# A change to a kernel

A Trainium2 kernel in raw Bass. Each change is traced through the code before it is run; then its result is given, and at the end why.

## The inputs

From the reference program:

~~~python
kernel_name = 'mk_conv_attn_hybrid_d2_conv_nhwc768_r4_42ea50'
~~~

The reference program's inputs, by name, type and shape:

~~~text
x: float32 [8, 16, 16, 192]
L0_conv_n1_w: float32 [192]
L0_conv_n1_b: float32 [192]
L0_conv_qkv_w: float32 [192, 576]
L0_conv_qkv_b: float32 [576]
L0_conv_proj_w: float32 [192, 192]
L0_conv_proj_b: float32 [192]
L0_conv_rel_pos_h: float32 [27, 16]
L0_conv_rel_pos_w: float32 [27, 16]
L0_conv_n2_w: float32 [192]
L0_conv_n2_b: float32 [192]
L0_conv_lin1_w: float32 [192, 768]
L0_conv_lin1_b: float32 [768]
L0_conv_lin2_w: float32 [768, 192]
L0_conv_lin2_b: float32 [192]
L1_attn_W_qkv: float32 [192, 576]
L1_attn_b_qkv: float32 [576]
L1_attn_W_out: float32 [192, 192]
L1_attn_b_out: float32 [192]
L1_ffn_phi: float32 [4, 256, 192]
L1_ffn_w1: float32 [4, 192, 768]
L1_ffn_b1: float32 [4, 768]
L1_ffn_w2: float32 [4, 768, 192]
L1_ffn_b2: float32 [4, 192]
~~~

## The kernel

This version passes the check below. Parts that the changes do not touch are left out, as marked.

~~~python
from contextlib import ExitStack
import concourse.bass as bass
from concourse import mybir
P = 128
F32 = mybir.dt.float32
F32R = mybir.dt.float32r
BF16 = mybir.dt.bfloat16
ALU = mybir.AluOpType
ACT = mybir.ActivationFunctionType
AX = mybir.AxisListType
B, H, W, D = 8, 16, 16, 192
T = H * W
TT = T // P
PAIRS = B // 2
NT = 2 * TT
N = NT * P
R1 = D - P
MLP = 4 * D
MC = MLP // P
WS, NH, HD = 14, 12, 16
G, HG = 3, 4
# ... lines 22 to 34 left out
AH, AD = 3, 64
NE, NS = 4, 256
ST = NE * NS // P
CQ, CK, CV = 0, G * P, 2 * G * P
CL1 = CV + D
CA = CL1 + MLP
CAV = CA + 3 * P
CPHI = CA + 3 * D
# ... lines 43 to 55 left out
def build(nc, x, xe, wall0, wall1, rel, wp, w2a, w2e, bias_cols, bias_rows, b2r, c_ident, c_keys,
          c_border, c_mask, out):
    with ExitStack() as ctx:
        def sb(name, shape, dt=F32):
            return ctx.enter_context(nc.sbuf_tensor(name, shape, dt))
        def sem(name):
            return ctx.enter_context(nc.semaphore(name))
        xres = sb("xres", [P, B * TT, D])
        ws = sb("ws", [P, 4, CW1], F32R)
        with nc.sbuf_tensor("room", [P, 4 * (WALL - CW1)], F32) as room:
            pass
        wx = sb("wx", [P, 4, WALL - CW1], F32R)
        xs = sb("xs", [P, 3, N + P + 4 * QT], F32R)
        ident = sb("ident", [P, P])
        wproj = sb("wproj", [P, 2, 2, D])
        bcol = sb("bcol", [P, 48])
        brow = sb("brow", [P, 2, D])
        stage = sb("stage", [P, 2, CHUNK])
        st6 = sb("st6", [P, NT + 1, 6])
        mv = sb("mv", [P, NT + 1, 2])
        rstd = sb("rstd", [P, NT + 1])
        mhalf = sb("mhalf", [P, NT + 1])
        xn = sb("xn", [P, NT + 1, 256])
        xt = sb("xt", [P, 2, N + P])
        nm = sb("nm", [P, 2, HG])
        rs = sb("rs", [P, 2, HG])
        cnm = nm.rearrange("p a b -> p (a b)").rearrange("p (a b) -> p a b", b=2)
        AREA = 16640
        area = sb("area", [P, AREA])
        ps = ctx.enter_context(nc.psum_tensor("ps", [P, 8, 512], F32))
        def views(spec):
            got, at = [], 0
            for shape in spec:
                size = 1
                for n in shape:
                    size *= n
                v = area[:, at:at + size]
                if len(shape) == 2:
                    v = v.rearrange("p (a b) -> p a b", b=shape[1])
                elif len(shape) == 3:
                    v = v.rearrange("p (a b c) -> p a b c", b=shape[1], c=shape[2])
                elif len(shape) == 4:
                    v = v.rearrange("p (a b c d) -> p a b c d", b=shape[1], c=shape[2], d=shape[3])
                got.append(v)
                at += size
            assert at <= AREA, at
            return got
        (qs, qb, ka, kae, pp, pt, xedge) = views([
            (2 * HP, T), (2 * HP, EREAL), (HP, 2, T), (HP, 2, EKEYS), (2, 2 * UH, EKEYS), (2, 2, 512), (D,)])
        ve = room[:, 0:NT * HP * VB].rearrange("p (t a c) -> p t a c", a=HP, c=VB)
        vee = room[:, NT * HP * VB:(NT + 3) * HP * VB].rearrange("p (t a c) -> p t a c", a=HP, c=VB)
        den = room[:, (NT + 3) * HP * VB:(NT + 3) * HP * VB + 2 * N].rearrange("p (u n) -> p u n", u=2)
        at = (NT + 3) * HP * VB + 2 * N
        relt = room[:, at:at + 2 * W * P].rearrange("p (a b) -> p a b", b=P)
        first = pp.rearrange("p a b c -> p (a b c)")[:, 0:2 * QKV].rearrange("p (k c) -> p k c", k=2)
        kc, kec = pt[:, 0, 1, 0:T], pt[:, 1, 0, 0:EKEYS]
# ... lines 112 to 124 stand in the diff
        ld_x, ld_w, ld_c, ld_l2, ld_w2, ld_p, ld_e, ld_q, ld_r = (
            sem(n) for n in ("ld_x", "ld_w", "ld_c", "ld_l2", "ld_w2", "ld_p", "ld_e", "ld_q", "ld_r"))
        setup_dve, setup_pool, setup_act, dve_own, pool_own = (
            sem(n) for n in ("setup_dve", "setup_pool", "setup_act", "dve_own", "pool_own"))
        w_split, q_hi, q_lo = (
            sem(n) for n in ("w_split", "q_hi", "q_lo"))
        ln_mv, ln_rstd, ln_xn, ln_tr, ln_tr_e, ln_xt, ln_xt_e, ln_hi, ln_split = (
            sem(n) for n in ("ln_mv", "ln_rstd", "ln_xn", "ln_tr", "ln_tr_e", "ln_xt", "ln_xt_e", "ln_hi", "ln_split"))
        a_q, a_k, a_v, a_qraw, a_ka, a_kb, a_ve, a_kae, a_rel, a_qa = (
            sem(n) for n in ("a_q", "a_k", "a_v", "a_qraw", "a_ka", "a_kb", "a_ve", "a_kae", "a_rel", "a_qa"))
        a_qw, a_qb, a_xw = (
            sem(n) for n in ("a_qw", "a_qb", "a_xw"))
        a_s, a_nm, a_p, a_t, a_pta, a_o, a_own, a_on = (
            sem(n) for n in ("a_s", "a_nm", "a_p", "a_t", "a_pta", "a_o", "a_own", "a_on"))
        o_tr, o_td, o_ta, o_proj, o_res = (
            sem(n) for n in ("o_tr", "o_td", "o_ta", "o_proj", "o_res"))
        b_h, b_gelu, b_y, b_res = (
            sem(n) for n in ("b_h", "b_gelu", "b_y", "b_res"))
        c_qk, c_v, c_qt, c_ve, c_s, c_nm, c_p, c_t, c_pt, c_o = (
# ... lines 144 to 153 stand in the diff
        def product(out_, wcols, xcols, weights_moving=False):
            x0, x1, x2 = xcols
            c0, c1 = wcols
            w_ = ws[:, :, c0:c1] if c0 < CW1 else wx[:, :, c0 - CW1:c1 - CW1]
            pairs = [(w_[:, 0], x0), (w_[:, 1], x0), (w_[:, 0], x1), (w_[:, 2], x2), (w_[:, 3], x2)]
            for n, (wp_, xp_) in enumerate(pairs):
                l, r = (xp_, wp_) if weights_moving else (wp_, xp_)
                last = mm(out_, l, r, start=n == 0, stop=n == len(pairs) - 1)
            return last
        def xcols(a, b):
            return [xs[:, k, a:b] for k in range(3)]
        def scols(a, b):
            return [s[:, a:b] for s in slots]
# ... lines 167 to 169 left out
            body(PAIRS - 1, False)
        def unit(u):
            if u < MAIN:
                return QR, 2, 2 * QT, u // HP, u % HP
            return P, 1, EKEYS, None, u - MAIN
# ... lines 175 to 181 stand in the diff
        def slot_cols(t, b, h):
            return t.rearrange("p (e b s) -> p e b s", e=NE, b=2)[:, 2 * h:2 * h + 2, b, :]
        gate = [sem(f"gate_{n}") for n in ("pe", "dve", "pool")]
        def gated(eng, n):
            eng.sem_inc(gate[n], 1)
# ... lines 187 to 196 left out
        def _(sp):
            sp.dma_start(xres[:, 0:NT, :], x[0:N].rearrange("(t p) d -> p t d", p=P)).then_inc(ld_x, 16)
# ... lines 199 to 201 left out
            for dst, src in ((ident[:], c_ident), (bcol[:], bias_cols), (brow[:], bias_rows), (kc, c_keys),
# ... lines 203 to 208 left out
            sp.dma_start(xres[:, NT:, :], x[N:].rearrange("(t p) d -> p t d", p=P)).then_inc(ld_r, 16)
# ... lines 210 to 216 left out
            sp.dma_start(w2x, w2e).then_inc(ld_w2, 16)
            sp.dma_start(b2row, b2r).then_inc(ld_w2, 16)
            for it in range(PAIRS):
                sp.wait_ge(d_res, 1 + NT * (it + 1))
                sp.dma_start(out[it * N:(it + 1) * N].rearrange("(t p) d -> p t d", p=P),
                             xres[:, it * NT:(it + 1) * NT, :]).then_inc(stored, 16)
            sp.wait_ge(stored, 16 * PAIRS)
        @block.gpsimd
        def _(pool):
            nc.gpsimd.memset(mhalf[:], -0.5).then_inc(setup_pool, 1)
            pool.wait_ge(setup_pool, 1)
            nc.gpsimd.memset(ot1[R1:P, :], 1.0).then_inc(setup_pool, 1)
# ... lines 229 to 231 left out
            def norm_scale(f, tiles, k):
# ... lines 233 to 266 left out
            def body(it, nxt, chunks):
# ... lines 268 to 271 left out
                gated(pool, 2)
                for k in range(3):
                    nc.gpsimd.tensor_copy(xs[:, k, N + P:].rearrange("p (i y x) -> p i y x", i=2, x=WS),
                                          xs[:, k, 0:N].bitcast(F32).rearrange("p (i y x) -> p i y x", i=2, x=W)[:, :, 0:WS, 0:WS])\
# ... lines 276 to 279 left out
                gated(pool, 2)
# ... lines 281 to 285 left out
                nc.gpsimd.tensor_copy(kef[:, :, EREAL // 2:EREAL], kf[:, :, WS * W:T]).then_inc(a_kae, 1)
                pool.wait_ge(a_qa, it * 4 + 4)
                pool.wait_ge(a_qw, it * 4 + 4)
                gated(pool, 2)
                nc.gpsimd.tensor_copy(qb[:, :, 0:EREAL // 2].rearrange("p a (y x) -> p a y x", x=EW),
                                      qs.rearrange("p a (y x) -> p a y x", x=W)[:, :, :, WS:W]).then_inc(a_qb, 1)
                nc.gpsimd.tensor_copy(qb[:, :, EREAL // 2:EREAL], qs[:, :, WS * W:T]).then_inc(a_qb, 1)
                if nxt:
                    norm_scale(it + 1, NT + 1, base + 1)
                for c in range(chunks):
                    split_chunk(it * per + QKV_CHUNKS + c, base + nxt + 4 * c)
            with pool.Fori(0, PAIRS - 1) as it:
                body(it, True, per)
# ... lines 299 to 306 stand in the diff
                    if ph == 1 and n == 1:
                        pool.wait_ge(o_res, 1 + 2 * PAIRS)
                    while chunk < upto:
# ... lines 310 to 315 stand in the diff
            start_counts(dve, "dve")
            def tiles_of(n, tiles):
                return [xres[:, n * NT + j, :] for j in range(NT)] + ([xedge] if tiles > NT else [])
            def front_norm(f, n, tiles, used=()):
                front_stats(f, n, tiles)
                front_scale(f, n, tiles, range(tiles), used)
            def front_stats(f, n, tiles):
                xt_ = tiles_of(n, tiles)
                if tiles > NT:
                    dve.wait_ge(ld_e, 16 * n)
                for j in range(tiles):
                    last = V.bn_stats(st6[:, j, :], xt_[j])
                last.then_inc(dve_own, 1)
                dve.wait_ge(dve_own, f + 1)
                gated(dve, 1)
                for j in range(tiles):
                    last = V.bn_aggr(mv[:, j, :], st6[:, j, :])
                last.then_inc(ln_mv, 1)
            def front_scale(f, n, tiles, js, used=()):
                xt_ = tiles_of(n, tiles)
# ... lines 336 to 340 left out
                for j in js:
                    V.tensor_scalar(xn[:, j, 0:D], xt_[j], mv[:, j, 0:1], rstd[:, j:j + 1], ALU.subtract, ALU.mult)
                    last = V.tensor_scalar(xn[:, j, D:256], xt_[j][:, P:D], mv[:, j, 0:1], rstd[:, j:j + 1],
                                           ALU.subtract, ALU.mult)
                if js[-1] == tiles - 1:
                    last.then_inc(ln_xn, 1)
            def front_split(f, tiles, *used, parts=(0, 1, 2)):
                c = tiles * P
                if 0 in parts:
                    dve.wait_ge(ln_xt, 2 * f + 2)
                    if tiles > NT:
                        dve.wait_ge(ln_xt_e, f + 1)
                    for s_, v_ in used:
                        dve.wait_ge(s_, v_)
                    V.tensor_copy(xs[:, 0, 0:c], xt[:, 0, 0:c])
                    V.tensor_copy(xs[:, 2, 0:c], xt[:, 1, 0:c]).then_inc(ln_hi, 1)
                if 1 in parts:
                    dve.wait_ge(ln_hi, f + 1)
                    V.tensor_tensor(xs[:, 1, 0:c], xt[:, 0, 0:c], xs[:, 0, 0:c].bitcast(F32), ALU.subtract)
                if 2 in parts:
                    V.tensor_tensor(xs[R1:P, 2, 0:c], xt[R1:P, 1, 0:c], xs[R1:P, 2, 0:c].bitcast(F32), ALU.subtract)\
                        .then_inc(ln_split, 1)
            def residual(it, banks, ready, n0, done):
                for b in range(2):
                    dve.wait_ge(ready, 2 * n0 + b + 2)
                    rows = xres[:, bass.ds(it * NT + 2 * b, 2), :]
                    V.tensor_tensor(rows, ps[:, banks[b], 0:2 * D].rearrange("p (t d) -> p t d", d=D), rows,
                                    ALU.add).then_inc(done, 1)
# ... lines 369 to 389 left out
            V.tensor_copy(identb[:], ident[:]).then_inc(setup_dve, 1)
            def body_a(it, nxt):
# ... lines 392 to 414 left out
                for u in range(UNITS + 2):
                    if u < UNITS:
# ... lines 417 to 421 left out
                        V.tensor_reduce(nm[0:rows, u % 2, 0:UH * parts],
                                        ps[0:rows, b0:b0 + UH, 0:parts * keys].rearrange("p h (t k) -> p h t k", k=keys),
                                        AX.X, ALU.max, negate=True).then_inc(a_nm, 1)
                    if u >= 2:
# ... lines 426 to 430 left out
                        V.reciprocal(dn, ps[32:64, 6, 0:n]).then_inc(a_own, 1)
# ... lines 432 to 434 left out
                        if parts == 2:
                            V.tensor_tensor(dst[:, i * T:i * T + n], ps[0:32, 6, 0:n], dn, ALU.mult).then_inc(a_on, 1)
                        else:
# ... lines 438 to 442 left out
                            V.tensor_tensor(d3[:, :, WS * W:T], p3[:, :, EREAL // 2:EREAL], n3[:, :, EREAL // 2:EREAL],
                                            ALU.mult).then_inc(a_on, 1)
# ... lines 445 to 453 left out
                    if 13 <= u < 16:
                        front_split(it + 1, front[2], (a_v, 3 * it + 4), parts=(u - 13,))
                residual(it, (6, 7), o_proj, it, o_res)
            loop(dve, body_a)
            def body_b(it, nxt):
                front_norm(it + (PAIRS + 1), it + 1 if nxt else 0, NT)
                front_split(it + (PAIRS + 1), NT, (b_h, MC * it + MC))
# ... lines 461 to 465 left out
            def body_c(it, nxt):
                front = it + (2 * PAIRS + 1), it + 1 if nxt else 0, NT
                front_stats(*front)
                for b in range(2):
                    dve.wait_ge(c_v, it * 2 + b + 1)
                    for t in range(2):
                        last = V.tensor_tensor(cv[:, 2 * b + t, :, 0:AD],
                                               ps[:, 3 + b, t * D:t * D + D].rearrange("p (h c) -> p h c", c=AD),
                                               brow[:, 1, :].rearrange("p (h c) -> p h c", c=AD), ALU.add)
# ... lines 475 to 477 left out
                for u in range(n + 2):
                    if u < n:
# ... lines 480 to 482 left out
                        V.reduce_max(cnm[:, u % 4, 0:1], ps[:, u % 3, 0:P], AX.X, negate=True)
                        V.reduce_max(cnm[:, u % 4, 1:2], ps[:, u % 3, P:3 * P], AX.X, negate=True).then_inc(c_nm, 1)
                    if u >= 2:
# ... lines 486 to 488 left out
                        po = ps[:, 5 + v % 2, 0:2 * (AD + 1)].rearrange("p (t c) -> p t c", c=AD + 1)
                        V.reciprocal(rs[:, v % 2, 0:2], po[:, :, AD]).then_inc(c_own, 1)
                        dve.wait_ge(c_own, base + v + 1)
                        V.tensor_tensor(co[:, 2 * b:2 * b + 2, AD * h:AD * h + AD], po[:, :, 0:AD],
                                        rs[:, v % 2, 0:2].unsqueeze(2).broadcast_to([P, 2, AD]), ALU.mult)\
                                            .then_inc(c_on, 1)
                    if u < 2:
                        front_scale(*front, range(2 * u, 2 * u + 2))
                    if 5 <= u < 8:
                        front_split(it + (2 * PAIRS + 1), NT, (c_v, 2 * it + 2), parts=(u - 5,))
                dve.wait_ge(o_tr, it + 1)
# ... lines 500 to 555 stand in the diff
            A = nc.scalar
            start_counts(act, "act")
            def front_turned(f, tiles, affine):
                for k in range(3 if tiles > NT else 2):
                    front_turned_part(f, affine, k)
            def front_turned_part(f, affine, k):
                def norm(k):
                    if not affine:
                        return {}
                    return dict(scale=bcol[:, affine + k:affine + k + 1], bias=bcol[:, affine + 2 + k:affine + 3 + k])
                if k == 0:
                    act.wait_ge(ln_split, f)
                if k < 2:
                    act.wait_ge(ln_tr, 2 * f + k + 1)
                    A.activation(xt[:, k, 0:N], ps[:, 7, :], ACT.Identity, **norm(k)).then_inc(ln_xt, 1)
                else:
                    act.wait_ge(ln_tr_e, f + 1)
                    for k in range(2):
                        last = A.activation(xt[:, k, N:N + P], ps[:, 7, k * P:k * P + P], ACT.Identity, **norm(k))
                    last.then_inc(ln_xt_e, 1)
            act.wait_ge(ld_q, 32)
            for k in range(2):
                last = A.copy(ws[:, 2 * k, 0:QKV], first[:, k])
            last.then_inc(q_hi, 1)
            act.wait_ge(ld_c, 16 * 6)
            A.copy(ka.rearrange("p a i t -> p (a i) t"), kc.unsqueeze(1).broadcast_to([P, 2 * HP, T]))\
                .then_inc(setup_act, 1)
            front_turned(0, NT + 1, N1)
            A.copy(kae.rearrange("p a i t -> p (a i) t"), kec.unsqueeze(1).broadcast_to([P, 2 * HP, EKEYS]))\
# ... lines 585 to 587 left out
            for a in range(HP):
                for r in (0, 1):
                    src = slice(32 * (2 * (a // G) + r), 32 * (2 * (a // G) + r) + HD)
                    last = A.activation(kae[64 * r:64 * r + HD, a, :, EREAL:EKEYS],
                                        kec[src, EREAL:EKEYS].unsqueeze(1).broadcast_to([HD, 2, EPAD]), ACT.Identity,
                                        bias=bcol[src, G + a % G:G + 1 + a % G])
            last.then_inc(setup_act, 1)
            def body_a(it, nxt):
                for g in range(G):
                    act.wait_ge(a_q, it * G + g + 1)
                    A.activation(qraw[:, g, :], ps[:, g, :], ACT.Identity, bias=bcol[:, g:g + 1]).then_inc(a_qraw, 1)
                for g in (1, 2):
                    act.wait_ge(a_k, it * G + g + 1)
                    for r in range(HG):
                        to = ka[64 * (r % 2):64 * (r % 2) + HD, r // 2 * G + g].rearrange("p i t -> p (i t)")
                        last = A.activation(to, ps[32 * r:32 * r + HD, G + g, :], ACT.Identity, scale=HD ** -0.5,
                                            bias=bcol[32 * r:32 * r + HD, G + g:G + g + 1])
                    last.then_inc(a_kb, 1)
                for q in range(4):
                    act.wait_ge(a_rel, it * 4 + q + 1)
                    position_terms(A.copy, 0, q).then_inc(a_qa, 1)
                base = it * UNITS
                for u in range(UNITS + 1):
                    if u >= 1:
# ... lines 612 to 616 left out
                        A.activation(pt[0:half, (u - 1) % 2, :, 0:wide], ps[0:half, 4:6, 0:wide], ACT.Copy)\
                            .then_inc(a_pta, 1)
                    if u < UNITS:
                        rows, parts, keys, i, h = unit(u)
                        act.wait_ge(a_nm, base + u + 1)
                        for k in range(UH * parts):
                            c0 = k % parts * keys
                            last = A.activation(pp[0:rows, u % 2, k, 0:keys],
                                                ps[0:rows, UH * (u % 2) + k // parts, c0:c0 + keys],
                                                ACT.Exp, bias=nm[0:rows, u % 2, k:k + 1])
# ... lines 627 to 631 left out
            def body_b(it, nxt):
                act.wait_ge(b_y, 1 + it * 2)
                for m in range(MC):
                    act.wait_ge(b_h, it * MC + m + 1)
                    A.activation(hT[:, m, :], ps[:, m % 4, :], ACT.Gelu, bias=bcol[:, L1B + m:L1B + m + 1])\
                        .then_inc(b_gelu, 1)
                front_turned(it + (PAIRS + 1), NT, N2 if nxt else 0)
            loop(act, body_b)
            def body_c(it, nxt):
                act.wait_ge(c_qk, it * 3 + 1)
                A.activation(cqk[:, 0, :], ps[:, 0, :], ACT.Identity, scale=AD ** -0.5, bias=bcol[:, CQB:CQB + 1])
                act.wait_ge(c_qk, it * 3 + 2)
                A.activation(cqk[:, 1, :], ps[:, 1, :], ACT.Identity, bias=bcol[:, CKB:CKB + 1])
                act.wait_ge(c_qk, it * 3 + 3)
                A.activation(cq2[0:AD, 0, :], ps[0:AD, 2, :], ACT.Identity, scale=AD ** -0.5, bias=bcol[0:AD, CQB + 1:CQB + 2])
                A.activation(cq2[0:AD, 1, :], ps[AD:P, 2, :], ACT.Identity, bias=bcol[AD:P, CKB + 1:CKB + 2])\
# ... lines 648 to 650 left out
                for u in range(n + 1):
                    if u < n:
                        act.wait_ge(c_nm, base + u + 1)
                        A.activation(cp[:, u % 2, 0:P], ps[:, u % 3, 0:P], ACT.Exp, bias=cnm[:, u % 4, 0:1])
                        A.activation(cp[:, u % 2, P:3 * P], ps[:, u % 3, P:3 * P], ACT.Exp, bias=cnm[:, u % 4, 1:2])\
                            .then_inc(c_p, 1)
                    if u >= 1:
                        act.wait_ge(c_t, base + u)
                        if u >= 3:
                            act.wait_ge(c_o, base + u - 2)
                        A.activation(cpt[:, (u - 1) % 2, :], ps[:, 3 + (u - 1) % 2, 0:3 * P], ACT.Copy)\
                            .then_inc(c_pt, 1)
                    if u in (2, 3):
                        front_turned_part(it + (2 * PAIRS + 1), 0, u - 2)
# ... lines 665 to 702 stand in the diff
                        front_turned_part(it + (3 * PAIRS + 1), 0, e - 1)
                    act.wait_ge(d_y, 1 + it * 2 * NE + 2 * e)
                    for m in range(MC):
# ... lines 706 to 711 stand in the diff
            tr = nc.tensor.transpose
            start_counts(pe, "pe")
            def front_turn(f, tiles):
                for k in range(3 if tiles > NT else 2):
                    front_turn_part(f, k)
            def front_turn_part(f, k, *free):
# ... lines 718 to 722 left out
                if k < 2:
                    for j in range(NT):
                        last = tr(ps[:, 7, j * P:j * P + P], xn[:, j, k * P:k * P + P], ident[:])
                    last.then_inc(ln_tr, 1)
                else:
                    for k in range(2):
                        last = tr(ps[:, 7, k * P:k * P + P], xn[:, NT, k * P:k * P + P], ident[:])
# ... lines 730 to 735 left out
            def scores_full(u, i, h):
                for t in range(2):
                    for k in range(UH):
                        q = slice(64 * k, 64 * k + 64)
                        keys = ka[q, operands(h), i, :].rearrange("p (y x) -> p y x", x=W)[:, 0:WS, 0:WS]
                        last = mm(ps[0:QR, UH * (u % 2) + k, 2 * QT * t:2 * QT * t + 2 * QT],
                                  qs[q, 2 * operands(h) + i, QR * t:QR * t + QR], keys, start=True, stop=True)
                return last
            def scores_border(u, h):
                for i in range(2):
                    for k in range(UH):
                        q = slice(64 * k, 64 * k + 64)
                        last = mm(ps[64 * i:64 * i + 64, UH * (u % 2) + k, 0:EKEYS],
                                  qb[q, 2 * operands(h) + i, :], kae[q, operands(h), i, :], start=True, stop=True)
                return last
            def queries(g):
                product(ps[:, g, :], (CQ + g * P, CQ + g * P + P), xcols(0, N)).then_inc(a_q, 1)
            def body_a(it, nxt):
                for g in range(G):
                    product(ps[:, 3 + g, :], (CK + g * P, CK + g * P + P), xcols(0, N)).then_inc(a_k, 1)
                pe.wait_ge(o_res, 1 + it * 2)
                pe.wait_ge(a_qraw, it * G + 3)
                gated(pe, 0)
# ... lines 759 to 784 left out
                product(ps[:, V_BANKS[2], 0:D], (CV, CV + D), xcols(N, N + P), True).then_inc(a_v, 1)
                base = it * UNITS
                for u in range(UNITS + 2):
# ... lines 788 to 799 left out
                    if 1 <= u <= UNITS:
# ... lines 801 to 806 left out
                        pe.wait_ge(a_pta, 1 + base + v)
# ... lines 808 to 816 left out
                    if u >= 2:
                        v = u - 2
                        rows, parts, keys, i, h = unit(v)
                        pe.wait_ge(a_pta, 1 + base + v + 1)
# ... lines 821 to 859 left out
            def body_b(it, nxt):
                pe.wait_ge(ln_split, it + (PAIRS + 1))
                for m in range(MC):
                    pe.wait_ge(b_gelu, 1 + it * MC + max(0, m - 3))
                    product(ps[:, m % 4, :], (CL1 + m * P, CL1 + m * P + P), xcols(0, N)).then_inc(b_h, 1)
                front_turn_part(it + (PAIRS + 1), 0)
                pe.wait_ge(ld_l2, 16)
                pe.wait_ge(b_gelu, 1 + it * MC + MC - 1)
                pe.wait_ge(b_res, 1 + it * 2)
                for j in range(NT):
                    dst = ps[:, 4 + j // 2, (j % 2) * D:(j % 2) * D + D]
                    mm(dst, ot1[L2ROW:L2ROW + 1, 0:P], wproj[L2ROW:L2ROW + 1, 0, 1, :], start=True, stop=False)
                    for m in range(MC):
                        if j == 0 and m == MC - 1:
                            pe.wait_ge(b_gelu, 1 + it * MC + MC)
# ... lines 875 to 881 left out
            def queries_keys(split):
                pe.wait_ge(ln_split, split)
                for k in range(3):
                    product(ps[:, k, :], (CA + k * P, CA + k * P + P), xcols(0, N)).then_inc(c_qk, 1)
            queries_keys(2 * PAIRS + 1)
            def body_c(it, nxt):
# ... lines 888 to 891 left out
                for u in range(-2, n + 1):
                    if u < 0:
                        for j in (2 * u + 4, 2 * u + 5):
                            last = product(ps[:, 5 + u, (j % 2) * D:(j % 2) * D + D], (CAV, CAV + D),
                                           xcols(j * P, j * P + P), True)
                        last.then_inc(c_v, 1)
                    if u + 2 < n:
# ... lines 899 to 907 left out
                        t0 = b * T
                        bank = ps[:, v % 3, :]
                        mm(bank[:, 0:P], q[:, t0:t0 + P], k[:, t0:t0 + P], start=True, stop=False)
                        mm(bank[:, 0:P], identb[:], maskb[:], start=False, stop=True)
                        mm(bank[:, P:3 * P], q[:, t0 + P:t0 + T], k[:, t0:t0 + T], start=True, stop=False)
                        mm(bank[:, 2 * P:3 * P], identb[:], maskb[:], start=False, stop=True).then_inc(c_s, 1)
                    if 0 <= u < n:
# ... lines 915 to 919 left out
                        for k in range(3):
                            last = tr(ps[:, 3 + u % 2, k * P:k * P + P], cp[:, u % 2, k * P:k * P + P], ident[:])
                        last.then_inc(c_t, 1)
                    if u >= 1:
# ... lines 924 to 928 left out
                        bank = ps[:, 5 + v % 2, :]
                        mm(bank[:, 0:AD + 1], cpt[:, v % 2, 0:P], cv[:, 2 * b, h, :], start=True, stop=True)
                        mm(bank[:, AD + 1:2 * AD + 2], cpt[:, v % 2, P:2 * P], cv[:, 2 * b, h, :], start=True, stop=False)
                        mm(bank[:, AD + 1:2 * AD + 2], cpt[:, v % 2, 2 * P:3 * P], cv[:, 2 * b + 1, h, :], start=False,
# ... lines 933 to 938 left out
                for j in range(NT):
                    tr(ps[:, 3, j * P:j * P + P], co[:, j, 0:P], ident[:])
                for j in range(NT):
                    last = tr(ps[0:R1, 4, j * P:j * P + P], co[:, j, P:D], ident[:])
                last.then_inc(o_tr, 1)
                pe.wait_ge(o_td, it + 1)
                pe.wait_ge(o_ta, it + 1)
                project(1, (5, 6))
            loop(pe, body_c)
# ... lines 948 to 1002 stand in the diff
                            pe.wait_ge(d_ss, 1 + it * 4 + 4)
                        pe.wait_ge(d_gelu, 1 + it * NE * MC + max(0, e * MC + m - 3))
                        product(ps[:, (e * MC + m) % 4, :], (CW1 + (e * MC + m) * P, CW1 + (e * MC + m) * P + P),
                                scols(512 * e, 512 * e + 512)).then_inc(d_h, 1)
                    pe.wait_ge(d_gelu, 1 + it * NE * MC + e * MC + MC - 1)
                    pe.wait_ge(d_ye, 1 + it * 2 * NE + 2 * e)
                    for b in range(2):
                        for s in range(2):
                            for m in range(MC):
                                if b + s == 0 and m == MC - 1:
                                    pe.wait_ge(d_gelu, 1 + it * NE * MC + e * MC + MC)
                                last = mm(ps[:, 4 + b, s * D:s * D + D], hTd[:, m, b * T + s * P:b * T + s * P + P],
                                          w2x[:, e * MC + m, :], start=m == 0, stop=m == MC - 1)
                        last.then_inc(d_y, 1)
                    if nxt and e < 2:
                        front_turn_part(it + (3 * PAIRS + 1), e)
# ... lines 1019 to 1027 stand in the diff
            loop(pe, body_d)
INPUTS = ("x", "xe", "wall0", "wall1", "rel", "wp", "w2a", "w2e", "bias_cols", "bias_rows", "b2r", "c_ident", "c_keys",
          "c_border", "c_mask")
def lay_out(v):
    import numpy as np
    f = np.float32
# ... lines 1034 to 1042 left out
    wall = np.concatenate([
        spread(qkv[:, 0:D]), spread(qkv[:, D:2 * D]), qkv[:, 2 * D:], v["c_lin1_w"],
        aq[:, 0:P], aq[:, D:D + P], aq[:, P:D], aq[:, D + P:2 * D], aq[:, 2 * D:],
        v["f_phi"].reshape(NE * NS, D).T, v["f_w1"].transpose(1, 0, 2).reshape(D, NE * MLP)], 1)
# ... lines 1047 to 1055 left out
    for n, (w, b) in enumerate(((v["c_proj_w"], v["c_proj_b"]), (v["a_W_out"], v["a_b_out"]))):
        wp[:, n, 0], wp[0:R1, n, 1], wp[R1, n, 1] = w[0:P], w[P:], b
# ... lines 1058 to 1060 left out
    cols[:, 0:G] = spread(cb[None, 0:D]).reshape(G, P).T
    cols[:, 0:G].reshape(HG, 32, G)[:, HD] = 1
    cols[:, G:2 * G] = spread(cb[None, D:2 * D]).reshape(G, P).T
# ... lines 1064 to 1068 left out
    cols[:, L1B:L1B + MC] = v["c_lin1_b"].reshape(MC, P).T
    cols[:, E1B:E1B + NE * MC] = v["f_b1"].reshape(NE * MC, P).T
# ... lines 1071 to 1105 left out
~~~

## The check

Each version is built for the chip and then run in the instruction-level simulator with its race detector on. The run must end, and the outputs must be finite and agree with the reference within bounds. A version can fail by a data race, a semaphore race, a deadlock, NaN or inf, wrong values, a read of memory that it has not written, or a refusal by the build. The simulator fills memory that was never written with NaN and refuses most reads of bytes that still belong to an earlier tile. The race detector takes semaphore waits and drains, with what follows from them, as order. Queue order serves between TensorE's matmuls and transposes, except in the row-tile case below; on another engine it does not order a compute instruction's write after an earlier compute instruction's read, whatever the distance. It also counts as data races, when nothing orders them, two engines on one PSUM bank and 32-partition quadrant, reads included; two matmuls from different row tiles of one tiling mode into one bank and quadrant; and two Pool instructions in which different Q7 cores both read or both write the same 16 partitions, the cores being counted from each operand's start partition. A wait on an engine's compute instruction covers its earlier compute instructions. Most reads of SBUF or PSUM bytes last written under another tensor's name are refused, padding included.

## Change 1, to the kernel above

~~~diff
--- before.py
+++ after.py
@@ -112,13 +112,15 @@
         qraw = pp.rearrange("p a b c -> p (a b c)")[:, 0:G * N].rearrange("p (g n) -> p g n", g=G)
         (hT, w2l) = views([(MC, N), (MC, D)])
         (cqk, cq2, cv, cp, cpt, co) = views([(2, N), (2, N), (NT, AH, AD + 1), (2, 3 * P), (2, 3 * P), (NT, D)])
-        (cc, _, ct, dt_, w2x, b2row) = views([(2, NE * NS), (1024,), (ST, N), (2, ST, T), (NE * MC, D), (NE, D)])
-        dd = cc, dt_[:, 0].rearrange("p s t -> p (s t)").rearrange("p (j c) -> p j c", j=2)
-        yy = area[:, 0:2 * ST * D].rearrange("p (b s d) -> p b s d", b=2, d=D)
-        dstart = 2 * NE * NS + 1024 + ST * N
-        hTd = area[:, dstart:dstart + MC * N].rearrange("p (a b) -> p a b", b=N)
+        (dd, dt_, _, ct, bc, w2x, b2row) = views([
+            (2, 2, NE * NS), (4, 2, T), (ST * 2,), (ST, N), (N,), (NE * MC, D), (NE, D)])
+        yy = area[:, 0:2 * ST * (D + 1)].rearrange("p (b s d) -> p b s d", b=2, d=D + 1)
+        hTd = area[:, 2 * ST * (D + 1):2 * ST * (D + 1) + MC * N].rearrange("p (a b) -> p a b", b=N)
         slots = [ws[:, k, 0:NE * 2 * NS] for k in range(3)]
-        dstat = sb("dstat", [P, 6, 2 * ST])
+        dstat = sb("dstat", [P, 5, 2 * ST])
+        ncm, csum, rcs = (dstat[:, k, :] for k in range(3))
+        pm = dstat[:, 3:5, :].rearrange("p a b -> p (a b)").rearrange("p (n s) -> p n s", s=ST)
+        nrm, rrs = sb("nrm", [P, NT]), sb("rrs", [P, NT])
         identb = sb("identb", [P, P], BF16)
         maskb = sb("maskb", [P, P], BF16)
         ot0, ot1 = area[:, AREA - 2 * N:AREA - N], area[:, AREA - N:AREA]
@@ -144,10 +146,10 @@
             sem(n) for n in ("c_qk", "c_v", "c_qt", "c_ve", "c_s", "c_nm", "c_p", "c_t", "c_pt", "c_o"))
         c_own, c_on = (
             sem(n) for n in ("c_own", "c_on"))
-        d_l, d_nrm, d_c, d_ct, d_cte = (
-            sem(n) for n in ("d_l", "d_nrm", "d_c", "d_ct", "d_cte"))
-        d_lt, d_ncm, d_dt, d_own, d_dn, d_dtr, d_de, d_da = (
-            sem(n) for n in ("d_lt", "d_ncm", "d_dt", "d_own", "d_dn", "d_dtr", "d_de", "d_da"))
+        d_l, d_ra, d_rv, d_rt, d_pm, d_nm, d_bt, d_bc, d_cs, d_ce = (
+            sem(n) for n in ("d_l", "d_ra", "d_rv", "d_rt", "d_pm", "d_nm", "d_bt", "d_bc", "d_cs", "d_ce"))
+        d_ncm, d_dt, d_rc, d_own, d_dn, d_dtr, d_de, d_da = (
+            sem(n) for n in ("d_ncm", "d_dt", "d_rc", "d_own", "d_dn", "d_dtr", "d_de", "d_da"))
         d_st, d_sh, d_ss, d_h, d_gelu, d_y, d_ye, d_o, d_res, stored = (
             sem(n) for n in ("d_st", "d_sh", "d_ss", "d_h", "d_gelu", "d_y", "d_ye", "d_o", "d_res", "stored"))
         mm = nc.tensor.matmul
@@ -175,7 +177,7 @@
         def operands(a):
             return a % 2 * G + a // 2
         from_one = dict(pe=(a_v, a_s, b_y, d_st, d_o, d_y, o_proj), dve=(o_res, b_res, a_on, d_res, d_ye, d_ss),
-                        act=(b_gelu, d_cte, d_gelu, a_pta))
+                        act=(b_gelu, d_gelu, a_pta))
         def start_counts(eng, name):
             for s_ in from_one[name]:
                 eng.sem_inc(s_, 1)
@@ -299,8 +301,19 @@
             body(PAIRS - 1, False, 0)
             k1 = (PAIRS - 1) * (4 * per + 1) + k0
             chunk = A_CHUNKS
+            def dispatch_combine(n):
+                for s in range(ST):
+                    pool.wait_ge(d_rc, n * ST + s + 1)
+                    nc.gpsimd.tensor_tensor(dt_[:, s % 4], dt_[:, s % 4],
+                                            rcs[:, 2 * s:2 * s + 2].unsqueeze(2).broadcast_to([P, 2, T]), ALU.mult)\
+                        .then_inc(d_dn, 1)
+                pool.wait_ge(d_bc, n + 1)
+                for s in range(ST):
+                    nc.gpsimd.tensor_tensor(ct[:, s, :], ct[:, s, :], bc, ALU.add).then_inc(d_cs, 1)
             for ph in range(1, 4):
                 for n in range(PAIRS):
+                    if ph == 3 and n:
+                        dispatch_combine(n - 1)
                     k1 += 1
                     norm_scale(4 * ph + n, NT, k1)
                     upto = min(NCHUNK, A_CHUNKS + max(0, 4 * ph + n - 4) + 2 * max(0, 4 * ph + n - 8))
@@ -310,6 +323,7 @@
                         split_chunk(chunk, k1, experts=chunk >= A_CHUNKS, final=chunk == NCHUNK - 1)
                         k1 += 4
                         chunk += 1
+            dispatch_combine(PAIRS - 1)
         @block.vector
         def _(dve):
             V = nc.vector
@@ -500,56 +514,60 @@
                 V.tensor_copy(ot1[0:R1, :], ps[0:R1, 4, :]).then_inc(o_td, 1)
                 residual(it, (5, 6), o_proj, it + PAIRS, o_res)
             loop(dve, body_c)
-            ncm, csum, rcs, nrm, rsum, rrs = (dstat[:, k, :] for k in range(6))
             def body_d(it, nxt):
-                for n in range(NT + 1):
-                    if n < NT:
-                        dve.wait_ge(d_l, it * NT + n + 1)
-                        V.reduce_max(nrm[:, n:n + 1], ps[:, n % 2 * 2:n % 2 * 2 + 2, :].rearrange("p a c -> p (a c)"),
-                                     AX.X, negate=True).then_inc(d_nrm, 1)
-                        for k in (2 * n, 2 * n + 1):
-                            dve.wait_ge(d_lt, it * ST + k + 1)
-                            V.tensor_reduce(ncm[:, 2 * k:2 * k + 2], ps[:, 6 + k % 2, :].rearrange("p (b t) -> p b t", b=2),
-                                            AX.X, ALU.max, negate=True).then_inc(d_ncm, 1)
-                    if n:
-                        k = 2 * n - 2
-                        dve.wait_ge(d_dt, it * ST + k + 2)
-                        V.reciprocal(rcs[:, 2 * k:2 * k + 4], csum[:, 2 * k:2 * k + 4]).then_inc(d_own, 1)
-                        dve.wait_ge(d_own, it * NT + n)
-                        for st in (k, k + 1):
-                            V.tensor_tensor(dt_[:, :, st, :], dt_[:, :, st, :],
-                                            rcs[:, 2 * st:2 * st + 2].unsqueeze(2).broadcast_to([P, 2, T]),
-                                            ALU.mult).then_inc(d_dn, 1)
-                for b in range(2):
-                    dve.wait_ge(d_dtr, it * NT + 2 * b + 1)
-                    V.tensor_copy(dd[b][:, 0, :], ps[:, 4 * b:4 * b + 2, :].rearrange("p a c -> p (a c)"))\
-                        .then_inc(d_de, 1)
-                for b in range(2):
-                    for h in range(2):
-                        dve.wait_ge(d_sh, it * 4 + 2 * b + h + 1)
-                        bank = 4 * b + h
+                for s in range(ST + 3):
+                    if s < ST:
+                        dve.wait_ge(d_l, it * ST + s + 1)
+                        V.tensor_reduce(ncm[:, 2 * s:2 * s + 2], ps[:, s % 4, :].rearrange("p (b t) -> p b t", b=2),
+                                        AX.X, ALU.max, negate=True).then_inc(d_ncm, 1)
+                        if s % 2:
+                            V.tensor_copy(ct[:, s, :], ps[:, s % 4, :]).then_inc(d_rv, 1)
+                    if 1 <= s <= ST:
+                        v = s - 1
+                        dve.wait_ge(d_dt, it * ST + v + 1)
+                        V.reciprocal(rcs[:, 2 * v:2 * v + 2], csum[:, 2 * v:2 * v + 2]).then_inc(d_rc, 1)
+                        dve.wait_ge(d_rt, it * ST + v + 1)
+                        V.tensor_reduce(pm[:, :, v], ps[:, 4 + v % 2, :].rearrange("p (n c) -> p n c", c=P),
+                                        AX.X, ALU.max).then_inc(d_pm, 1)
+                    if s == ST:
+                        dve.wait_ge(d_pm, it * ST + ST)
+                        V.tensor_reduce(nrm[:], pm, AX.X, ALU.max, negate=True).then_inc(d_nm, 1)
+                    if s >= 4 and s % 2 == 0:
+                        dve.wait_ge(d_dtr, it * ST + s - 3)
+                        V.tensor_copy(dd[:, :, :, (s - 4) * P:(s - 3) * P],
+                                      ps[:, 6 + s % 2, :].rearrange("p (b j c) -> p b j c", b=2, c=P)).then_inc(d_de, 1)
+                dve.wait_ge(d_bt, it + 1)
+                V.tensor_copy(bc, ps[:, 4, :]).then_inc(d_bc, 1)
+                for h in range(2):
+                    for b in range(2):
+                        dve.wait_ge(d_sh, it * 4 + 2 * h + b + 1)
+                        bank = 4 * h + 2 * b
                         V.tensor_tensor(slot_cols(slots[1], b, h), ps[:, bank, :].rearrange("p (e s) -> p e s", e=2),
                                         slot_cols(slots[0], b, h).bitcast(F32), ALU.subtract)
                         V.tensor_tensor(slot_cols(slots[2], b, h)[R1:P],
-                                        ps[R1:P, bank + 2, :].rearrange("p (e s) -> p e s", e=2),
+                                        ps[R1:P, bank + 1, :].rearrange("p (e s) -> p e s", e=2),
                                         slot_cols(slots[2], b, h)[R1:P].bitcast(F32), ALU.subtract).then_inc(d_ss, 1)
-                V.reciprocal(rrs[:, 0:NT], rsum[:, 0:NT])
                 if nxt:
                     front_norm(it + (3 * PAIRS + 1), it + 1, NT, [(d_st, 1 + 4 * it + 4)])
                 for e in range(NE):
                     for b in range(2):
                         dve.wait_ge(d_y, 1 + it * 2 * NE + 2 * e + b + 1)
-                        V.tensor_tensor(yy[:, b, 2 * e:2 * e + 2, :],
+                        if e + b == 0:
+                            V.memset(yy[:, :, :, D:D + 1], 1.0)
+                        V.tensor_tensor(yy[:, b, 2 * e:2 * e + 2, 0:D],
                                         ps[:, 4 + b, 0:2 * D].rearrange("p (s d) -> p s d", d=D),
                                         b2row[:, e, :].unsqueeze(1).broadcast_to([P, 2, D]), ALU.add).then_inc(d_ye, 1)
                     if nxt and e == 3:
-                        front_split(it + (3 * PAIRS + 1), NT, (d_l, NT * it + NT), (d_lt, ST * it + ST))
-                for n in range(NT):
-                    if n % 2 == 0:
-                        dve.wait_ge(d_o, 1 + it * 2 + n // 2 + 1)
-                    xt_ = xres[:, it * NT + n, :]
-                    V.scalar_tensor_tensor(xt_, ps[:, 6 + n // 2, (n % 2) * D:(n % 2) * D + D], rrs[:, n:n + 1], xt_,
-                                           ALU.mult, ALU.add).then_inc(d_res, 1)
+                        front_split(it + (3 * PAIRS + 1), NT, (d_l, ST * it + ST))
+                for k in range(2):
+                    dve.wait_ge(d_o, 1 + it * 2 + k + 1)
+                    po = ps[:, 6 + k, 0:2 * (D + 1)].rearrange("p (t c) -> p t c", c=D + 1)
+                    V.reciprocal(rrs[:, 2 * k:2 * k + 2], po[:, :, D]).then_inc(d_own, 1)
+                    dve.wait_ge(d_own, it * 2 + k + 1)
+                    for t in range(2):
+                        xt_ = xres[:, it * NT + 2 * k + t, :]
+                        V.scalar_tensor_tensor(xt_, po[:, t, 0:D], rrs[:, 2 * k + t:2 * k + t + 1], xt_,
+                                               ALU.mult, ALU.add).then_inc(d_res, 1)
             loop(dve, body_d)
         @block.scalar
         def _(act):
@@ -665,38 +683,31 @@
                 act.wait_ge(o_tr, it + 1)
                 A.activation(ot0[:], ps[:, 3, :], ACT.Copy).then_inc(o_ta, 1)
             loop(act, body_c)
-            ncm, csum, rcs, nrm, rsum, rrs = (dstat[:, k, :] for k in range(6))
             def body_d(it, nxt):
-                act.wait_ge(d_o, 1 + it * 2)
-                for n in range(NT + 1):
-                    if n < NT:
-                        act.wait_ge(d_nrm, it * NT + n + 1)
-                        if n >= 2:
-                            act.wait_ge(d_ct, it * NT + n - 1)
-                        A.activation(cc[:, n % 2, :], ps[:, n % 2 * 2:n % 2 * 2 + 2, :].rearrange("p a c -> p (a c)"),
-                                     ACT.Exp, bias=nrm[:, n:n + 1], accum_out=rsum[:, n:n + 1]).then_inc(d_c, 1)
-                    if n:
-                        act.wait_ge(d_ct, it * NT + n)
-                        A.activation(ct[:, :, n * P - P:n * P], ps[:, 4:6, :].rearrange("p a (s c) -> p (a s) c", c=P), ACT.Copy)\
-                            .then_inc(d_cte, 1)
-                    if n < NT:
-                        for k in (2 * n, 2 * n + 1):
-                            act.wait_ge(d_ncm, it * ST + k + 1)
-                            for b in range(2):
-                                last = A.activation(dt_[:, b, k, :], ps[:, 6 + k % 2, b * T:b * T + T], ACT.Exp,
-                                                    bias=ncm[:, 2 * k + b:2 * k + b + 1],
-                                                    accum_out=csum[:, 2 * k + b:2 * k + b + 1])
-                            last.then_inc(d_dt, 1)
-                for b in range(2):
-                    act.wait_ge(d_dtr, it * NT + 2 * b + 2)
-                    A.activation(dd[b][:, 1, :], ps[:, 4 * b + 2:4 * b + 4, :].rearrange("p a c -> p (a c)"), ACT.Copy)\
-                        .then_inc(d_da, 1)
-                for b in range(2):
-                    for h in range(2):
-                        act.wait_ge(d_st, 1 + it * 4 + 2 * b + h + 1)
-                        bank = 4 * b + h
+                for s in range(ST + 4):
+                    if s < ST:
+                        if s % 2 == 0:
+                            act.wait_ge(d_l, it * ST + s + 1)
+                            A.activation(ct[:, s, :], ps[:, s % 4, :], ACT.Copy).then_inc(d_ra, 1)
+                        act.wait_ge(d_ncm, it * ST + s + 1)
+                        if s >= 4:
+                            act.wait_ge(d_dtr, it * ST + s - 3)
+                        for b in range(2):
+                            last = A.activation(dt_[:, s % 4, b, :], ps[:, s % 4, b * T:b * T + T], ACT.Exp,
+                                                bias=ncm[:, 2 * s + b:2 * s + b + 1],
+                                                accum_out=csum[:, 2 * s + b:2 * s + b + 1])
+                        last.then_inc(d_dt, 1)
+                    if s >= 4 and s % 2:
+                        act.wait_ge(d_dtr, it * ST + s - 3)
+                        A.activation(dd[:, :, :, (s - 4) * P:(s - 3) * P],
+                                     ps[:, 6 + s % 2, :].rearrange("p (b j c) -> p b j c", b=2, c=P), ACT.Copy)\
+                            .then_inc(d_da, 1)
+                for h in range(2):
+                    for b in range(2):
+                        act.wait_ge(d_st, 1 + it * 4 + 2 * h + b + 1)
+                        bank = 4 * h + 2 * b
                         A.activation(slot_cols(slots[0], b, h), ps[:, bank, :].rearrange("p (e s) -> p e s", e=2), ACT.Copy)
-                        A.activation(slot_cols(slots[2], b, h), ps[:, bank + 2, :].rearrange("p (e s) -> p e s", e=2),
+                        A.activation(slot_cols(slots[2], b, h), ps[:, bank + 1, :].rearrange("p (e s) -> p e s", e=2),
                                      ACT.Copy).then_inc(d_sh, 1)
                 for e in range(NE):
                     if nxt and e in (1, 2):
@@ -706,6 +717,9 @@
                         act.wait_ge(d_h, it * NE * MC + e * MC + m + 1)
                         A.activation(hTd[:, m, :], ps[:, (e * MC + m) % 4, :], ACT.Gelu_apprx_tanh,
                                      bias=bcol[:, E1B + e * MC + m:E1B + e * MC + m + 1]).then_inc(d_gelu, 1)
+                for s in range(ST):
+                    act.wait_ge(d_cs, it * ST + s + 1)
+                    A.activation(ct[:, s, :], ct[:, s, :], ACT.Exp).then_inc(d_ce, 1)
             loop(act, body_d)
         @block.tensor
         def _(pe):
@@ -948,55 +962,61 @@
             pe.wait_ge(o_res, 1 + 4 * PAIRS)
             def body_d(it, nxt):
                 pe.wait_ge(ln_split, it + (3 * PAIRS + 1))
-                for n in range(NT + 1):
-                    if n < NT:
-                        if n >= 2:
-                            pe.wait_ge(d_c, it * NT + n - 1)
-                        for c in range(2):
-                            last = product(ps[:, n % 2 * 2 + c, :], (CPHI + 512 * c, CPHI + 512 * c + 512),
-                                           xcols(n * P, n * P + P), True)
-                        last.then_inc(d_l, 1)
-                    if n:
-                        pe.wait_ge(d_c, it * NT + n)
-                        if n > 1:
-                            pe.wait_ge(d_cte, 1 + it * NT + n - 1)
-                        for s in range(ST):
-                            last = tr(ps[:, 4 + s // 4, (s % 4) * P:(s % 4) * P + P], cc[:, (n - 1) % 2, s * P:s * P + P], ident[:])
-                        last.then_inc(d_ct, 1)
-                    if n < NT:
-                        for k in (2 * n, 2 * n + 1):
-                            if k < 2:
-                                pe.wait_ge(d_res, 1 + it * NT)
-                            else:
-                                pe.wait_ge(d_dt, it * ST + k - 1)
-                            product(ps[:, 6 + k % 2, :], (CPHI + k * P, CPHI + k * P + P), xcols(0, N))\
-                                .then_inc(d_lt, 1)
-                def turn_dispatch(n, tiles):
-                    for s in tiles:
-                        last = tr(ps[:, 2 * n + s // 4, (s % 4) * P:(s % 4) * P + P],
-                                  dt_[:, n // 2, s, n % 2 * P:n % 2 * P + P], ident[:])
-                    return last
-                pe.wait_ge(d_dn, it * ST + ST - 2)
-                for n in range(2):
-                    turn_dispatch(n, range(ST - 2))
-                pe.wait_ge(d_dn, it * ST + ST)
-                pe.wait_ge(d_cte, 1 + it * NT + NT)
+                def to_slots(b, h):
+                    for part in range(2):
+                        for j in range(2):
+                            last = mm(ps[:, 4 * h + 2 * b + part, :], xn[:, 2 * b + j, part * P:part * P + P],
+                                      dd[:, b, j, 512 * h:512 * h + 512], start=j == 0, stop=j == 1)
+                    last.then_inc(d_st, 1)
+                for s in range(ST + 3):
+                    if s < ST:
+                        if s >= 4:
+                            pe.wait_ge(d_dt, it * ST + s - 3)
+                            if s % 2:
+                                pe.wait_ge(d_rv, it * 4 + s // 2 - 1)
+                        product(ps[:, s % 4, :], (CPHI + s * P, CPHI + s * P + P), xcols(0, N)).then_inc(d_l, 1)
+                    if 1 <= s <= ST:
+                        v = s - 1
+                        pe.wait_ge(d_rv if v % 2 else d_ra, it * 4 + v // 2 + 1)
+                        if v >= 2:
+                            pe.wait_ge(d_pm, it * ST + v - 1)
+                        for n in range(NT):
+                            last = tr(ps[:, 4 + v % 2, n * P:n * P + P], ct[:, v, n * P:n * P + P], ident[:])
+                        last.then_inc(d_rt, 1)
+                    if s >= 3:
+                        v = s - 3
+                        if v == 0:
+                            pe.wait_ge(d_res, 1 + it * NT)
+                        pe.wait_ge(d_dn, it * ST + v + 1)
+                        if v >= 2:
+                            pe.wait_ge(d_da if v % 2 else d_de, it * 4 + v // 2)
+                        for n in range(NT):
+                            last = tr(ps[:, 6 + v % 2, n * P:n * P + P],
+                                      dt_[:, v % 4, n // 2, n % 2 * P:n % 2 * P + P], ident[:])
+                        last.then_inc(d_dtr, 1)
+                    if s == ST + 1:
+                        pe.wait_ge(d_dt, it * ST + 6)
+                        pe.wait_ge(d_rv, it * 4 + 3)
+                        pe.wait_ge(d_de, it * 4 + 2)
+                        pe.wait_ge(d_da, it * 4 + 2)
+                        gated(pe, 0)
+                        to_slots(0, 0)
+                pe.wait_ge(d_nm, it + 1)
                 for n in range(NT):
-                    turn_dispatch(n, range(ST - 2, ST) if n < 2 else range(ST)).then_inc(d_dtr, 1)
+                    last = tr(ps[:, 4, n * P:n * P + P], nrm[:, n:n + 1].broadcast_to([P, P]), ident[:])
+                last.then_inc(d_bt, 1)
+                pe.wait_ge(d_dt, it * ST + 8)
+                pe.wait_ge(d_rv, it * 4 + 4)
+                to_slots(1, 0)
+                pe.wait_ge(d_bc, it + 1)
+                pe.wait_ge(d_de, it * 4 + 4)
+                pe.wait_ge(d_da, it * 4 + 4)
+                gated(pe, 0)
                 for b in range(2):
-                    pe.wait_ge(d_de, it * 2 + b + 1)
-                    pe.wait_ge(d_da, it * 2 + b + 1)
-                    if b:
-                        gated(pe, 0)
-                    for h in range(2):
-                        for part in range(2):
-                            for j in range(2):
-                                last = mm(ps[:, 4 * b + 2 * part + h, :], xn[:, 2 * b + j, part * P:part * P + P],
-                                          dd[b][:, j, 512 * h:512 * h + 512], start=j == 0, stop=j == 1)
-                        last.then_inc(d_st, 1)
+                    to_slots(b, 1)
                 pe.wait_ge(ld_w2, 32)
                 pe.wait_ge(w_split, NCHUNK - QKV_CHUNKS)
-                pe.wait_ge(d_ss, 1 + it * 4 + 3)
+                pe.wait_ge(d_ss, 1 + it * 4 + 2)
                 for e in range(NE):
                     for m in range(MC):
                         if e == 0 and m == 2:
@@ -1019,9 +1039,11 @@
                 pe.wait_ge(d_ye, 1 + it * 2 * NE + 2 * NE - 2)
                 for n in range(NT):
                     for s in range(ST):
+                        if n == 0:
+                            pe.wait_ge(d_ce, it * ST + s + 1)
                         if n == 0 and s == ST - 2:
                             pe.wait_ge(d_ye, 1 + it * 2 * NE + 2 * NE)
-                        last = mm(ps[:, 6 + n // 2, (n % 2) * D:(n % 2) * D + D], ct[:, s, n * P:n * P + P],
+                        last = mm(ps[:, 6 + n // 2, (n % 2) * (D + 1):(n % 2 + 1) * (D + 1)], ct[:, s, n * P:n * P + P],
                                   yy[:, n // 2, s, :], start=s == 0, stop=s == ST - 1)
                     if n % 2:
                         last.then_inc(d_o, 1)
~~~

### Trace

1. The hunks, in order.
- Views: new `dd` (2,2,1024), `dt_` (4,2,256), `ct`, `bc`; `yy` rows widen to D+1; `hTd` moves; `pm`, `nrm`, `rrs` are new.
- Semaphores: `d_ra, d_rv, d_rt, d_pm, d_nm, d_bt, d_bc, d_cs, d_ce, d_rc` added; `d_cte` leaves `from_one`.
- Pool: `dispatch_combine` scales `dt_`, adds `bc` to `ct`.
- DVE `body_d`: reduces banks 0-3 and 4-5, copies odd `ct` and even `dd` columns, `bc`, memset of `yy`.
- ACT `body_d`: copies even `ct`, Exp into `dt_`, odd `dd` columns, final Exp of `ct`; `act.wait_ge(d_o, 1 + it * 2)` removed.
- PE `body_d`: logits in banks 0-3, transposes into 4-5 and 6-7, broadcast transpose of `nrm`, `to_slots`, output of width 193.

2. Constants: N=512, T=256, NT=4, ST=8, MC=6. Offsets in `area` (floats): `dd` 0-4096, `dt_` 4096-6144, gap 16, `ct` 6160-10256, `bc` 10256-10768, `w2x` 10768-15376, `b2row` 15376-16144, under AREA 16640. The old layout ended at 2048+1024+4096+4096+4608+768 = 16640, so the new one is smaller. `yy` is 0-3088 and `hTd` 3088-6160, ending where `ct` begins. All are views of the tensor `area`, so no name changes. `dstat` loses 64 bytes, `nrm` and `rrs` add 32.

3. Banks 0-3, the readers of the logits. PE: `product(ps[:, s % 4, :], ...).then_inc(d_l, 1)`, all 128 partitions. At it=0, s=0 `d_l` becomes 1.
DVE at s=0: `dve.wait_ge(d_l, it * ST + s + 1)`, value 1, then `V.tensor_reduce(ncm[...], ps[:, s % 4, :]...)` reads bank 0.
ACT at s=0: `if s % 2 == 0: act.wait_ge(d_l, it * ST + s + 1)`, value 1, then `A.activation(ct[:, s, :], ps[:, s % 4, :], ACT.Copy).then_inc(d_ra, 1)` reads bank 0.
Both are released by the same increment.

4. Does any wait order ACT's copy after DVE's reduce? `act.wait_ge(d_ncm, it * ST + s + 1)` stands after the copy, so it guards only the Exp. At s=0 nothing earlier in ACT's `body_d` waits on DVE. At s=2 ACT's last DVE wait was `d_ncm >= 2`, the reduce of bank 1. At s=4 it has waited `d_ncm >= 4` (bank 3), while the reduce of s=4 raises the count to 5.

5. Does any wait order DVE's reduce after ACT's copy? `d_ra` is waited on only by PE: `pe.wait_ge(d_rv if v % 2 else d_ra, ...)`. At s=0 DVE waits on `d_l` alone, and `d_l` = 1 cannot depend on the copy, which itself needs `d_l` = 1. At s=2 DVE has waited `d_dt >= 1` and `d_rt >= 1`, both about tile 0. The product of s=2 follows PE's wait `d_ra >= 1` only, again tile 0. The two reads of bank 0 at s=0, and of banks 2, 0, 2 at s=2, 4, 6, are unordered over all four quadrants. The check counts two engines on one bank and quadrant as a data race, reads included. The Trainium skill, PSUM — Partial Sum Buffer, states that a ScalarE read with a VectorE read on one bank and quadrant raises the collision error on trn2.

6. Odd s. DVE at s=1: reduce `.then_inc(d_ncm, 1)`, then `V.tensor_copy(ct[:, s, :], ps[:, s % 4, :]).then_inc(d_rv, 1)`. ACT at s=1 waits `d_ncm >= 2` and runs Exp on `ps[:, 1, ...]`. The increment comes from the reduce, before the copy; ACT never waits on `d_rv`. DVE's copy and ACT's Exp read bank 1 together, a second conflict of the same kind, repeated at s=3, 5, 7.

7. Can the run reach step 3? The phases before `body_d` change only in Pool, where `dispatch_combine` first appears at `ph == 3 and n`. PE enters on `ln_split >= it + 13`, unchanged. Pool's `norm_scale(12)` is issued before `dispatch_combine(0)`, so the entry to it=0 is as before.

8. Deadlock among the new waits? Pool order: norm 12, combine 0, norm 13, combine 1, and so on to combine 3. Combine 0 needs `d_rc` 1-8 and `d_bc >= 1`, which DVE gives before `front_norm(13)`. PE at s=3 waits `d_dn >= 1`, which needs `d_rc` 1, `d_dt` 1, `d_ncm` 1: all from s=0. ACT at s=4 waits `d_dtr >= 1`, given at PE's s=3. PE at s=5 waits `d_de >= 1` (v=2); DVE gives it at s=4 after `d_l >= 5`, `d_rt >= 4`, `d_dtr >= 1`, all issued by PE's s=4. PE at s=6 (v=3) waits `d_da >= 1`; ACT gives it at s=5 after `d_dtr >= 2`. At s=9 `d_de >= 2` comes from DVE's s=6, `d_da >= 2` from ACT's s=7. `d_de >= 4` needs `d_dtr >= 7` (PE s=9), `d_da >= 4` needs `d_dtr >= 8` (PE s=10). Per trip `d_de, d_da, d_ra, d_rv` rise by 4, matching `it * 4`; at it=3 the last waits are 16. No cycle among printed lines. The chunk schedule against `w_split` lies partly in left-out lines.

9. Reuse of banks 0-3 at s>=4: `d_dt >= s - 3` covers ACT's Exp and its earlier copy of tile s-4, and for odd s `d_rv >= s // 2 - 1` covers DVE's copy (s=5 gives 1, tile 1). These writes are ordered. Banks 4-5: `d_pm >= v - 1` covers the reduce of v-2; the `nrm` transposes wait `d_nm`, which follows `d_pm` 8.

10. Removed `act.wait_ge(d_o, ...)`. ACT at it=1, s=0 writes `ct[:, 0]`, read by the output matmuls of it=0. It waits `d_l >= 9`, an increment on a later PE matmul, and a wait on an engine's compute instruction covers its earlier compute instructions, so this closes. `dd` overwrites `yy` only after `d_dtr`, likewise later on PE.

11. The memset of `yy[..., D]` overwrites `dd` bytes after `d_y`, which follows `to_slots` on PE. `hTd` over `dt_` follows `d_h`, after the `d_dtr` transposes. Both are ordered.

12. Legality. Pool's operands are SBUF and start at partition 0. Output width is 2×193 = 386 floats, within a bank; groups n=0 and n=1 run one after the other. DVE instructions take one PSUM input each. On the step-0 operand `nrm[:, n:n + 1].broadcast_to([P, P])` of a transpose the Trainium skill does not say, and it leaves a small chance of refusal at build.

13. Forecast. The ACT copy and DVE reduce on bank 0 at it=0, s=0 are unordered on every schedule and come first in the new code; the odd-tile conflict of step 6 follows. A build refusal of the broadcast operand is only possible. The version is expected to fail by a PSUM bank conflict, a data race.

Verdict before the run: it fails with a data race (chance of passing: 3 in 100).

### Result

The version failed with a data race.

~~~text
PsumBankConflict: PSUM bank conflict (core 0): Activation READ(ps) and the earlier DVE READ(ps) both use PSUM bank 0, partitions 0-31, and nothing orders them: the earlier instruction is DVE instruction #774 and engine Activation is only synchronized with DVE instructions through #773.
Prior Instruction I-1671 : DVE TensorReduce wait:S[d_l]>=R[DVE_tmp_1668] out=[dt.float32@dstat_set:[[80, 128], [1, 2]]] in=[dt.float32@ps_set:[[4096, 128], [256, 2], [1, 256]]] op=AluOpType.max axis=AxisListType.X negate=True  update:S[d_ncm]++1
Current Instruction I-2714 : ACT Activation wait:S[d_l]>=R[Activation_tmp_2711] out=[dt.float32@area_set+6160:[[16640, 128], [1, 512]]] in=[dt.float32@ps_set:[[4096, 128], [1, 512]], 0, 1, 0] func=ActivationFunctionType.Copy  update:S[d_ra]++1
~~~

## Trying a fix

Steps 3 to 5 found the reported pair: DVE #774 is the d_ncm reduce of bank 0, and I-2714 is ACT's d_ra copy, synchronized with DVE only through #773. Step 6's odd-tile twin is mended too. ACT's copy must follow d_ncm, and its odd Exp must follow d_rv.

~~~diff
--- before.py
+++ after.py
@@ -687,8 +687,10 @@
                 for s in range(ST + 4):
                     if s < ST:
+                        act.wait_ge(d_ncm, it * ST + s + 1)
                         if s % 2 == 0:
                             act.wait_ge(d_l, it * ST + s + 1)
                             A.activation(ct[:, s, :], ps[:, s % 4, :], ACT.Copy).then_inc(d_ra, 1)
-                        act.wait_ge(d_ncm, it * ST + s + 1)
+                        else:
+                            act.wait_ge(d_rv, it * 4 + s // 2 + 1)
                         if s >= 4:
                             act.wait_ge(d_dtr, it * ST + s - 3)
~~~

Each logits bank is now read by DVE first and by ACT afterwards: even tiles through d_ncm, odd tiles through d_rv. DVE raises both without needing ACT's work on the same tile, so no cycle appears. At s=7 the d_rv wait is for it * 4 + 4, the trip's total. The remaining risk is a second fault hidden behind the first, in left-out waits or in later bank reuse; the printed chains appear closed. Chance of passing: 80 in 100.

The patched version passed the check.

The run confirms both waits together; neither was tried alone, so the odd-tile one is not proven necessary by a run, and the patched version was not run on a chip. The patch cures the fault and keeps the change whole. It gives up the overlap of the two engines' reads of one tile. ACT's `d_l` wait on even tiles is now implied by `d_ncm`, as DVE waits on `d_l` before that reduce. The second fault that the forecast allowed for did not appear.

## Why change 1 failed

The rule comes from the check: two engines on one PSUM bank and quadrant are a race, reads included, unless waits or drains, with what follows from them, order them. The Trainium skill, PSUM — Partial Sum Buffer, adds that on trn2 such overlapping reads mostly return wrong data. Before the change, ACT's Exp waited on `d_nrm` or `d_ncm`, each raised by DVE's reduce, its last read of that logits bank; the change gave each bank a further read outside that wait.

The trace in hindsight. Steps 3 to 5 decided it. The second conflict, in step 6, was not reached by the failing run; the patched version orders it as well. The doubt of step 12 is settled for the build: the transpose of `nrm[:, n:n + 1].broadcast_to([P, P])` was built, since the failing run reached the simulator. Step 8 left the chunk schedule to left-out lines; the patched version ends. Step 8's "all from s=0" is loose: DVE raises `d_rc` to 1 in its s=1, for tile 0, after `d_l >= 2`, which makes no cycle. Step 11 names only `dt_` under `hTd`; `hTd` also covers `dd` from 3088, whose readers, the `to_slots` matmuls, stand before the `d_h` products on PE, so that order holds too.

To carry over. When a change gives a matmul result in PSUM a second reader on another engine, check that where the two reads share a bank and 32-partition quadrant, waits put one after the other, directly or through another engine, and that the increment waited on covers the last read of the first reader; a shared wait on the matmul's semaphore alone leaves them unordered.
